# A change to a kernel

A Trainium2 kernel in raw Bass. Each change is traced through the code before it is run; then its result is given, and at the end why.

## The inputs

From the reference program:

~~~python
kernel_name = 'mk_flamingo_gated_d1_seqx_r4_f6b77b'
~~~

The reference program's inputs, by name, type and shape:

~~~text
x: float32 [8, 256, 512]
ctx_2048: float32 [8, 256, 512]
mask_SxS2_bc0: bool [256, 256]
mask_BxS2_bk0: bool [8, 256]
g_xattn: float32 [1]
g_ffn: float32 [1]
L0_xattn_Wq: float32 [512, 512]
L0_xattn_bq: float32 [512]
L0_xattn_Wk: float32 [128, 512]
L0_xattn_bk: float32 [128]
L0_xattn_Wv: float32 [128, 512]
L0_xattn_bv: float32 [128]
L0_xattn_Wo: float32 [512, 512]
L0_xattn_bo: float32 [512]
L0_ffn_gate: float32 [8, 512]
L0_ffn_expert_bias: float32 [8]
L0_ffn_w1: float32 [8, 256, 512]
L0_ffn_w2: float32 [8, 512, 256]
L0_ffn_w3: float32 [8, 256, 512]
L0_ffn_shared_w1: float32 [256, 512]
L0_ffn_shared_w2: float32 [512, 256]
L0_ffn_shared_w3: float32 [256, 512]
~~~

## The kernel

This version passes the check below. Parts that the changes do not touch are left out, as marked.

~~~python
from contextlib import ExitStack
import concourse.bass as bass
from concourse import mybir
ALU = mybir.AluOpType
ACT = mybir.ActivationFunctionType
AX_X = mybir.AxisListType.X
F32 = mybir.dt.float32
F32R = mybir.dt.float32r
BF16 = mybir.dt.bfloat16
U8 = mybir.dt.uint8
I32 = mybir.dt.int32
P = 128
B = 8
L = 256
D = 512
NT = L // P
DC = D // P
H = 32
HD = D // H
G = 8
R = H // G
CH = 4
E = 8
HID = 256
HC = HID // P
TILES = B * NT
UNITS = 32
# ... lines 28 to 32 left out
SPLIT = 6
SEQS = (SPLIT, B - SPLIT)
CAP = SPLIT * L
REGION = CAP + P
SPARE = E - 1
PHASE_ROWS = E * REGION + P
ROWS = 2 * PHASE_ROWS
# ... lines 40 to 46 stand in the diff
TAIL = [(0, "MT3"), (30, "W0"), (31, "W1")]
TAIL2 = [(1, "X0"), (2, "X1"), (4, "H0"), (5, "H1"), (6, "G"), (8, "D0"), (9, "D1"), (18, "R")]
END = [(0, "MT3"), (24, "W0"), (25, "W1")]
END2 = [(1, "X0"), (2, "X1"), (4, "H0"), (5, "H1"), (6, "G"), (8, "D0"), (9, "D1"), (15, "R")]
LAST2 = [(0, "X0"), (1, "X1"), (2, "G"), (7, "R")]
AFTER = ["H0", "H1", "D0", "D1"]
ROUTE, ROUTED = 18, 4
END_UNITS = 26
FIRST_SLOT = 17
# ... lines 56 to 64 stand in the diff
    at, rate = (9, 2) if attn else (9, 3) if prev else (4, 6)
    first = (u - at) * rate
    return range(max(first, 0), max(min(first + rate, ROUTE), 0))
def items(attn, nxt, prev, old):
# ... lines 69 to 72 left out
def batch_of(b, u, name):
    at = (u, name)
    return b if at in MAXT else b - 1 if at in TAIL + END else b - 2 if at in TAIL2 + END2 + LAST2 else b + 1
def hold(eng, met, *waits):
    waits = [(s, n) for s, n in waits if not (isinstance(n, int) and n <= 0)]
    if all(isinstance(n, int) for _, n in waits):
# ... lines 79 to 87 left out
def build(nc, x, ctxT, bc_mask, bc_maskT, pad_mask, g_xattn, g_ffn, WqT, bq, WkT, bk, WvT, bv, WoT, bo,
          gateT, expert_bias, w13T, w2T, s1T, s2T, s3T, ident_in, out):
    with ExitStack() as ctx:
        def sb(name, shape, dt=F32):
            return ctx.enter_context(nc.sbuf_tensor(name, shape, dt))
        def shared(name, shape, dt, later, later_shape, later_dt):
            with nc.sbuf_tensor(name, shape, dt) as first:
                pass
            return first, sb(later, later_shape, later_dt)
        def sem(name):
            return ctx.enter_context(nc.semaphore(name))
        def dram(name, shape, dt=F32):
            return nc.dram_tensor(name, shape, dt).ap()
        q_d = dram("q_d", (B, CH, P, 3, L))
        k_d = dram("k_d", (B, G, HD + 1, 3, L))
        a_d = dram("a_d", (B, G, 32, CH * L))
# ... lines 104 to 110 stand in the diff
        probs = sb("probs", [P, 8, 2 * L])
        room = sb("room", [P, 2, NT * D])
        c_raw = room[:, 0].rearrange("p (c q) -> p c q", c=DC)
# ... lines 114 to 126 left out
        NG = 4
        qst, yb = shared("qst", [P, CH, 8, L], F32R, "yb", [P, TILES, D], F32)
        kst, back = shared("kst", [P, CH, 2, L], F32R, "back", [P, NG, 2, D], BF16)
# ... lines 130 to 140 left out
        x_row = sb("x_row", [P, NT, ROW])
# ... lines 142 to 181 left out
        both = sb("both", [P, NT, E], BF16)
        score = sb("score", [P, NT, 2])
        m1 = sb("m1", [P, NT])
        down = sb("down", [P, NT, E])
        earlier = sb("earlier", [P, P], BF16)
        ones = sb("ones", [P, P], BF16)
        start = sb("start", [P, 2, E])
        base = sb("base", [P, E])
# ... lines 190 to 196 stand in the diff
            spans.append(spans[-1] + n)
            at = kv[:, spans[-2]:spans[-1]]
            return at if dt is F32 else at.bitcast(dt)
        zeros = table(ROW)
        tens, jobs, below = table(EACH), table(JOBS[0]), table(E * E)
        got, n_of, tiles_to, step = table(E), table(E), table(E), table(E)
# ... lines 203 to 209 stand in the diff
        flat = room[:, :, :].rearrange("p a n -> p (a n)")
        NX, NEAR = 8, 4
# ... lines 212 to 224 stand in the diff
            return xr_near[:, k] if k < NEAR else xr_far[:, k - NEAR]
        def k_staged(b):
            return k_first if isinstance(b, int) and b == 0 else k_sg
        ps1 = [ctx.enter_context(nc.psum_tensor(f"ps1_{i}", [P, 2, L], F32)) for i in range(2)]
        ps2 = [ctx.enter_context(nc.psum_tensor(f"ps2_{i}", [P, 2, L], F32)) for i in range(2)]
        psa = [ctx.enter_context(nc.psum_tensor(f"psa_{i}", [P, 512], F32)) for i in range(2)]
# ... lines 231 to 233 left out
        ps_h, ps_o = ps1, [ps[:, :, :].rearrange("p a q -> p (a q)") for ps in ps2]
# ... lines 235 to 265 left out
        s_p2 = sem("s_p2")
# ... lines 267 to 284 left out
        s_xbf = sem("s_xbf")
        s_xhi = sem("s_xhi")
        s_eg = sem("s_eg")
        s_rt = sem("s_rt")
        s_pos = sem("s_pos")
        s_here = sem("s_here")
        s_tail = sem("s_tail")
        s_sent = [sem(f"s_sent{i}") for i in range(2)]
        s_zero = sem("s_zero")
        s_iota = sem("s_iota")
        s_kvz = sem("s_kvz")
# ... lines 296 to 301 stand in the diff
        s_yw = sem("s_yw")
        s_yb = sem("s_yb")
        s_tin = [sem(f"s_tin{i}") for i in range(NX)]
        s_xT = sem("s_xT")
        s_xTc = sem("s_xTc")
        s_up = sem("s_up")
        s_sl = sem("s_sl")
        s_hid = sem("s_hid")
# ... lines 310 to 312 left out
        s_res = sem("s_res")
        s_og = [sem(f"s_og{i}") for i in range(NO)]
        s_back = [sem(f"s_back{i}") for i in range(NG)]
# ... lines 316 to 335 left out
        def wait(eng, s, n):
            if isinstance(n, int) and n <= 0:
                return
            eng.wait_ge(s, n)
# ... lines 340 to 344 left out
        N_ITEMS = BASE + N_FULL * (B - 3) + N_7 + N_8 + len(LAST2)
        late = {name: N_ITEMS + k for k, name in enumerate(AFTER)}
        def phase(k):
            return int(k >= JOBS[0])
# ... lines 349 to 352 left out
        def landed(eng, sems, n):
            for i, one in enumerate(sems):
                eng.wait_ge(one, 16 * len(range(i, n, len(sems))))
# ... lines 356 to 367 left out
        def numbered(attn, nxt, prev, old, base):
# ... lines 369 to 371 left out
            at = {u: [name for v, name in order if v == u] for u in range(UNITS)}
# ... lines 373 to 375 left out
        def _(sp):
# ... lines 377 to 393 left out
            def ready(*waits):
                hold(sp, (s_const, 16 * N_CONST), *waits)
# ... lines 396 to 441 left out
            def load_r(b, h):
                ready((s_rw, b * 64 + 32 * h + 32), (s_ln2, b * LN2))
                sp.dma_start(f(a_lo[:, 2 * h:2 * h + 2, :].rearrange("p c q -> p (c q)")),
                             r_d[b, h].unsqueeze(1).broadcast_to([G, HD, 2 * L])).then_inc(s_rr[h], 16)
            def load_residual(b):
                ready((s_yw, b * 16))
                if isinstance(b, int) and b == 0:
                    sp.wait_ge(s_cprep, 5)
                sp.dma_start(x2[:, :, :], x[b].rearrange("t p d -> p t d")).then_inc(s_xr, 16)
            def store_y(b, idx):
# ... lines 452 to 461 stand in the diff
                return sp.value_load(job_tile[p][0:1, at:at + 1], min_val=0, max_val=ROWS // P - 1)
            def tile_in(k):
                if k == 0:
                    sp.wait_ge(s_spare, 32)
                    sp.wait_ge(s_vtmp, B)
                    sp.wait_ge(s_kw, 32 * B)
                    for i in range(2):
                        sp.wait_ge(s_qw[i], 64 * B)
# ... lines 470 to 486 stand in the diff
            def step(s):
                if s == 0:
                    sp.wait_ge(s_pv, B * G)
# ... lines 490 to 495 stand in the diff
                if 0 <= s - FIRST_SUM - 2 < SPLIT * NT:
                    store_out(s - FIRST_SUM - 2)
            def prepare(nb, idx, par):
# ... lines 499 to 509 left out
            def body(b, attn, nxt, prev, old, base, par0):
                idx, _, at = numbered(attn, nxt, prev, old, base)
                for u in range(units(attn, prev)):
# ... lines 513 to 557 left out
                    if isinstance(b, int) and b == B and u == 12:
                        for k in range(NEAR):
                            tile_in(k)
                    if slot(b, u) is not None:
                        step(slot(b, u))
# ... lines 563 to 568 stand in the diff
            for s, n in ((s_kw, 32 * B), (s_rw, 64 * B),
                         (s_qw[0], 64 * B), (s_qw[1], 64 * B), (s_aw[0], 32 * B), (s_aw[1], 32 * B)):
                sp.wait_ge(s, n)
        @block.gpsimd
        def _(pool):
            pool.memset(mhalf[:, :], -0.5).then_inc(s_prep, 1)
            pool.memset(mx[:, :, :], 0.0).then_inc(s_prep, 1)
            def routing_constants():
                pool.memset(ones[:, :], 1.0).then_inc(s_iota, 1)
                pool.memset(earlier[:, :], 1.0).then_inc(s_iota, 1)
                pool.wait_ge(s_iota, 2)
                pool.affine_select(earlier[:, :], earlier[:, :], pattern=[[1, P]], base=0, channel_multiplier=-1,
                                   compare_op=ALU.is_gt, fill=0.0).then_inc(s_iota, 1)
                pool.iota(start[:, :, :], pattern=[[PHASE_ROWS, 2], [REGION, E]], base=0, channel_multiplier=0,
# ... lines 583 to 622 stand in the diff
                    if c or k:
                        pool.wait_ge(s_rows, 4 * c + k)
                    pool.memset(tile.bitcast(F32), value).then_inc(s_rows, 1)
            def ready(*waits):
                hold(pool, (s_prep, 4 + E), *waits)
# ... lines 628 to 632 left out
            def deviation2(b, t):
                pool.wait_ge(s_ln2, b * LN2 + 3 * t + 3)
                pool.tensor_tensor(rs2[:, t:t + 1], ve2[:, t:t + 1], mhalf[:, 0:1], ALU.pow).then_inc(s_rs2, 1)
            def values(b, c, idx):
# ... lines 637 to 639 left out
                ready(*waits)
# ... lines 641 to 643 left out
            def normalise(b, h):
                pool.wait_ge(s_rr[h], b * 16 + 16)
                pool.wait_ge(s_ar[h], b * 16 + 16)
                half = a_dn[:, 2 * h:2 * h + 2, :]
                pool.tensor_tensor(half, half, a_lo[:, 2 * h:2 * h + 2, :].bitcast(F32), ALU.mult).then_inc(s_an, 1)
# ... lines 649 to 652 left out
            def residual_bias(b):
                pool.wait_ge(s_xr, b * 16 + 16)
                if isinstance(b, int) and b == 0:
                    pool.wait_ge(s_cprep, 4)
                pool.tensor_tensor(x2[:, :, :], x2[:, :, :], tgbo[:, :].unsqueeze(1).broadcast_to([P, NT, D]), ALU.add)\
                    .then_inc(s_xrb, 1)
            def down_weights(b, which):
# ... lines 660 to 667 stand in the diff
            def body(b, attn, nxt, prev, old, base, par0):
                idx, _, at = numbered(attn, nxt, prev, old, base)
                if isinstance(b, int) and b == B - 1:
                    table_constants()
                    pool.wait_ge(s_free, base)
# ... lines 673 to 682 left out
                if attn:
                    values(b, 3, None)
# ... lines 685 to 707 stand in the diff
                    pool.wait_ge(s_wlo, N_W[2])
                    for e in range(FIRST_W13):
                        pool.dma_start(w13[:, e], w13T[e]).then_inc(s_w13, 16)
                if attn and nxt and old:
                    one = bass.ds(b + (FIRST_W13 - 2), 1)
                    pool.dma_start(w13[:, one].rearrange("p o c n -> p (o c) n"),
                                   w13T[one].rearrange("o p (c n) -> p (o c) n", c=DC)).then_inc(s_w13, 16)
            def prepare(nb, idx, par):
# ... lines 716 to 729 left out
                for e in range(E):
                    pool.memset(down[:, :, e:e + 1], float(E - e)).then_inc(s_prep, 1)
                routing_constants()
# ... lines 733 to 740 stand in the diff
            masks = [(m_u8[:, 0], bc_mask.rearrange("(t p) k -> p t k", p=P)),
                     (row0, bc_mask[0].partition_broadcast(P)), (pad_u8[:, :], pad_mask),
# ... lines 743 to 754 left out
            def item(name, b, n, par, idx, bank=None):
                m = bank or psm[par]
                if name in ("T0", "T1"):
                    t = int(name[1])
                    act.wait_ge(s_item, n + 1)
                    act.activation(x_hi[:, :, t * P:t * P + P], m[:, :].rearrange("p (c q) -> p c q", c=DC), ACT.Copy)\
                        .then_inc(s_thi, 1)
                elif name == "K":
                    act.wait_ge(s_item, n + 1)
                    wait(act, s_qw[1], b * 64)
                    act.activation(k_staged(b)[:, hi, :], m[:, 0:L], ACT.Identity, bias=bk_c[:, 0:1]).then_inc(s_khi, 1)
                elif name[0] == "Q":
                    c = int(name[1])
                    act.wait_ge(s_item, n + 1)
                    wait(act, s_qw[c % 2], b * 64 + 32 * (c // 2))
                    if c == 1 and k_staged(b) is k_sg:
                        act.wait_ge(s_kw, b * 32 + 32)
                    act.activation(q_sg[:, c % 2, hi, :], m[:, 0:L], ACT.Identity, bias=bq_c[:, c:c + 1])\
                        .then_inc(s_qhi, 1)
                elif name[0] == "X":
                    t = int(name[1])
                    act.wait_ge(s_xn2, b * NT + t + 1)
                    wait(act, s_sent[1], b * 16 * NT)
                    act.activation(x_row[:, t, 0:D // 2].bitcast(BF16), x_n[:, t, :], ACT.Copy).then_inc(s_xbf, 1)
                    act.wait_ge(s_item, n + 1)
                    act.activation(x_hi[:, :, t * P:t * P + P], m[:, :].rearrange("p (c q) -> p c q", c=DC), ACT.Copy)\
                        .then_inc(s_xhi, 1)
                    if isinstance(b, int) and b == B - 1:
                        act.activation(twin[:, t, 0:D // 2].bitcast(BF16), x_n[:, t, :], ACT.Copy).then_inc(s_twin, 1)
                elif name[0] == "H":
                    h = int(name[1])
                    act.wait_ge(s_item, n + 1)
                    act.activation(s_g[:, h, :], m[:, 0:L], ACT.Tanh, scale=0.5).then_inc(s_silu, 1)
            def exps(b, v):
                act.wait_ge(s_p2, b * UNITS + v + 1)
                wait(act, s_pv, b * G + (v - 8) // 4 + 1)
                if isinstance(b, int) and b == 0 and v == 0:
                    act.wait_ge(s_kw, 32)
                act.activation(probs[:, v % 8, :], ps2[v % 2][:, :, :].rearrange("p h q -> p (h q)"), ACT.Exp,
                               scale=HD ** -0.5).then_inc(s_exp, 1)
# ... lines 795 to 815 stand in the diff
                wait(act, s_den[(g // 2) % 2], b * 64 + 32 * (g // 4))
                act.activation(a_sb[:, (g // 2) % 2, g % 2, :], psa[g % 2][:, 0:L], ACT.Copy).then_inc(s_aev, 1)
# ... lines 818 to 824 left out
            def body(b, attn, nxt, prev, old, base, par0):
                idx, par, at = numbered(attn, nxt, prev, old, base)
                for u in range(units(attn, prev)):
# ... lines 828 to 837 left out
                    if u == (7 if prev else 3) and old:
                        act.wait_ge(s_free, idx["G"] + 1)
                        act.activation(eg[:, :, :], lg[:, :, :], ACT.Exp, scale=-1.0).then_inc(s_eg, 1)
# ... lines 841 to 845 left out
                    if attn if v >= 0 else prev:
                        exps(b if v >= 0 else b - 1, v % UNITS)
                    w = v - 6
                    if w % 4 == 0 and (attn if w >= 0 else prev):
                        values_out(b if w >= 0 else b - 1, w % UNITS // 4)
# ... lines 851 to 858 stand in the diff
        def _(dve):
            def stats1(nb, t):
# ... lines 861 to 863 left out
                if t == NT - 1:
# ... lines 865 to 872 left out
                    dve.tensor_scalar(ve1[:, :], mv1[:, :, 1], EPS, None, ALU.add).then_inc(s_ln1, 1)
            def norm1(nb, t):
                dve.wait_ge(s_rs1, nb + 1)
                dve.tensor_scalar(x_n[:, t, :], x_n[:, t, :], mv1[:, t, 0:1], rs1[:, t:t + 1],
                                  ALU.subtract, ALU.mult).then_inc(s_xn1, 1)
# ... lines 878 to 883 left out
            dve.tensor_tensor(unlike, m_u8[:, 0], row0.unsqueeze(1).broadcast_to([P, NT, L]), ALU.not_equal).then_inc(s_same, 1)
            dve.wait_ge(s_same, 2)
            dve.tensor_reduce(differs[:, :], unlike, mybir.AxisListType.XY, ALU.max).then_inc(s_same, 1)
            def padding():
                dve.wait_ge(s_count, 1)
                dve.tensor_copy(general[:, :], psa[0][0:B, 0:1]).then_inc(s_same, 1)
                dve.tensor_scalar(same[:, :], psa[0][0:B, 0:1], 0.0, None, ALU.is_equal).then_inc(s_same, 1)
                dve.wait_ge(s_same, 5)
                dve.scalar_tensor_tensor(pad01, row0[0:B], same[:, 0:1], pad_u8[:, :], ALU.mult, ALU.max).then_inc(s_same, 1)
                dve.wait_ge(s_same, 6)
                dve.tensor_scalar(pad_f[:, :], pad01, MASKED, None, ALU.mult).then_inc(s_cprep, 1)
            def constants():
                dve.tensor_scalar(mneg[:, :, :], m_u8[:, 0], MASKED, None, ALU.mult).then_inc(s_cprep, 1)
                dve.tensor_scalar(mnegT[:, :, :], m_u8[:, 1], MASKED, None, ALU.mult).then_inc(s_cprep, 1)
                dve.wait_ge(s_gate, 1)
                dve.tensor_scalar(tgbo[:, :], tgbo[:, :], gates[:, 0:1], None, ALU.mult).then_inc(s_cprep, 1)
                dve.tensor_copy(ident_b[:, :], ident[:, :]).then_inc(s_cprep, 1)
            def norm2_stats(b, t, n):
# ... lines 902 to 906 left out
                dve.tensor_scalar(ve2[:, t:t + 1], mv2[:, t, 1:2], EPS, None, ALU.add).then_inc(s_ln2, 1)
            def norm2(b, t):
                dve.wait_ge(s_rs2, b * NT + t + 1)
                dve.tensor_scalar(x_n[:, t, :], x2[:, t, :], mv2[:, t, 0:1], rs2[:, t:t + 1],
                                  ALU.subtract, ALU.mult).then_inc(s_xn2, 1)
            def route(b, which):
# ... lines 913 to 926 left out
                steps += [lambda: dve.scalar_tensor_tensor(sel[:, :, :], oh[:, :, 0], MASKED, sel[:, :, :],
                                                           ALU.mult, ALU.add)]
                steps += best(1)
                steps += [lambda: dve.tensor_tensor(both[:, :, :], oh[:, :, 0], oh[:, :, 1], ALU.add),
# ... lines 931 to 937 stand in the diff
                        dve.wait_ge(s_eg, b + 1)
                    else:
                        dve.wait_ge(s_rt, b * ROUTE + n)
                    steps[n]().then_inc(s_rt, 1)
# ... lines 942 to 948 stand in the diff
                                  base[:, :].unsqueeze(1).broadcast_to([P, NT, E]), ALU.add).then_inc(s_pos, 1)
                dve.wait_ge(s_pos, b * ROUTED + 1)
                dve.tensor_tensor(base[:, :], m[:, NT * E:NT * E + E], base[:, :], ALU.add).then_inc(s_free, 1)
                dve.wait_ge(s_rt, b * ROUTE + ROUTE)
                dve.tensor_tensor(cand[:, :, :, :], oh[:, :, :, :], row[:, :, :].unsqueeze(2).broadcast_to([P, NT, 2, E]),
                                  ALU.mult).then_inc(s_pos, 1)
                dve.wait_ge(s_pos, b * ROUTED + 2)
# ... lines 956 to 979 stand in the diff
                                                   tens.unsqueeze(1).broadcast_to([P, E, EACH]), ALU.is_gt),
                         lambda: dve.tensor_reduce(n_of, many, AX_X, ALU.add),
                         lambda: dve.tensor_tensor(pairs, n_of.unsqueeze(1).broadcast_to([P, E, E]),
                                                   below.rearrange("p (i e) -> p i e", i=E), ALU.mult),
                         lambda: dve.tensor_reduce(tiles_to, pairs, AX_X, ALU.add),
                         lambda: dve.tensor_scalar(step, n_of, -1.0, float(REGION // P), ALU.mult, ALU.add),
                         lambda: dve.tensor_tensor(after, jobs[:, 0:n].unsqueeze(2).broadcast_to([P, n, E]),
                                                   tiles_to.unsqueeze(1).broadcast_to([P, n, E]), ALU.is_ge),
                         lambda: dve.tensor_reduce(job_sum[:, 0:n], after[:, :, 0:E - 1], AX_X, ALU.add),
                         lambda: dve.tensor_copy(job_expert[p], job_sum[:, 0:n]),
                         lambda: dve.tensor_tensor(after, after, step.unsqueeze(1).broadcast_to([P, n, E]), ALU.mult),
                         lambda: dve.tensor_reduce(job_sum[:, 0:n], after, AX_X, ALU.add),
# ... lines 992 to 1010 stand in the diff
                    dve.wait_ge(s_table, TABLE)
                    dve.tensor_copy(base[:, :], start[:, 1]).then_inc(s_table, 1)
# ... lines 1013 to 1020 stand in the diff
                dve.tensor_copy(xT[:, k % 2], ps_x).then_inc(s_xTc, 1)
            def turned(k):
                dve.wait_ge(s_hT, k + 1)
                wait(dve, s_dn, k - 1)
                dve.tensor_copy(hidT[:, k % 2], ps_t).then_inc(s_hTc, 1)
            def combine(i):
                dve.wait_ge(s_both, i + 1)
                if i < TILES - NT:
                    dve.wait_ge(s_yb, 16 * (i // 4) + 16)
                else:
                    dve.wait_ge(s_free, late["D1"] + 1)
# ... lines 1032 to 1045 left out
            def half_low(b, h):
                dve.wait_ge(s_ghi, b * HC + h + 1)
                dve.tensor_tensor(g_lo[:, h, :], s_g[:, h, :], g_hi[:, h, :].bitcast(F32), ALU.subtract)\
                    .then_inc(s_glo, 1)
            def item(name, b, n, par, bank=None):
# ... lines 1051 to 1056 left out
                elif name == "K":
                    dve.wait_ge(s_khi, b + 1)
                    dve.scalar_tensor_tensor(k_staged(b)[:, lo, :], m[:, 0:L], bk_c[:, 0:1], k_staged(b)[:, hi, :].bitcast(F32),
                                             ALU.add, ALU.subtract).then_inc(s_free, 1)
                elif name[0] == "Q":
                    dve.wait_ge(s_qhi, b * CH + k + 1)
                    dve.scalar_tensor_tensor(q_sg[:, k % 2, lo, :], m[:, 0:L], bq_c[:, k:k + 1],
                                             q_sg[:, k % 2, hi, :].bitcast(F32),
                                             ALU.add, ALU.subtract).then_inc(s_free, 1)
                elif name[0] == "V":
                    dve.wait_ge(s_item, n + 1)
                    wait(dve, s_vst, b * CH)
# ... lines 1069 to 1087 left out
                elif name[0] == "G":
                    dve.wait_ge(s_item, n + 1)
                    both = m[:, 0:2 * NT * E].rearrange("p (t h e) -> p t h e", t=NT, h=2)
# ... lines 1091 to 1098 left out
                elif name[0] == "D":
                    dve.wait_ge(s_item, n + 1)
                    dve.scalar_tensor_tensor(x2[:, k, :], m[:, :], gates[:, 1:2], x2[:, k, :],
                                             ALU.mult, ALU.add).then_inc(s_free, 1)
# ... lines 1103 to 1115 left out
            def body(b, attn, nxt, prev, old, base, par0):
                idx, par, at = numbered(attn, nxt, prev, old, base)
                for u in range(units(attn, prev)):
                    if slot(b, u) is not None:
                        step_of(slot(b, u))
                    if attn:
                        g, w = u // 4, u % 4
                        c = g // 2
                        dve.wait_ge(s_p1, b * UNITS + u + 1)
# ... lines 1125 to 1133 left out
                    if u in (4, 19 if attn else 18) and prev:
# ... lines 1135 to 1137 left out
                        wait(dve, s_rw, b * 64 - 128 + 32 * h + 32)
# ... lines 1139 to 1147 left out
                            norm2_stats(b - 1, int(name[1]), idx[name])
                    if old:
                        route(b - 2, route_at(u, attn, prev))
# ... lines 1151 to 1167 stand in the diff
            for i in range(SPLIT * NT, TILES):
                combine(i)
        @block.tensor
        def _(pe):
# ... lines 1172 to 1185 left out
            def item(name, b, n, par, idx, bank=None):
                m = bank or psm[par]
                wait(pe, s_free, n - 1)
# ... lines 1189 to 1203 left out
                elif name == "R":
                    if isinstance(b, int) and b == 0:
                        pe.wait_ge(s_iota, 5)
                    pe.wait_ge(s_rt, b * ROUTE + 15)
                    for t in range(NT):
                        at = t * E
# ... lines 1210 to 1212 left out
                    at = NT * E
# ... lines 1214 to 1226 left out
                elif name[0] == "G":
                    pe.wait_ge(s_free, idx["X1"] + 1)
                    for t in range(NT):
                        at = 2 * t * E
# ... lines 1231 to 1274 left out
            def pv(b, g):
# ... lines 1276 to 1278 left out
                wait(pe, s_aev, b * G + g - 1)
# ... lines 1280 to 1286 left out
            def turn_in(k):
                pe.wait_ge(s_tin[k % NX], 16 * (k // NX) + 16)
# ... lines 1289 to 1291 left out
                wait(pe, s_xTc, k)
# ... lines 1293 to 1295 left out
                last.then_inc(s_xT, 1)
            def expert(k):
                p = phase(k)
                if k in (0, JOBS[0]):
                    pe.wait_ge(s_table, (TABLE + 1) * p + LISTED)
                at = k - p * JOBS[0]
                return pe.value_load(job_expert[p][0:1, at:at + 1], min_val=0, max_val=E - 1)
            def products(k, e):
                if k == 0:
                    pe.wait_ge(s_mx, B * UNITS)
                    pe.wait_ge(s_w13, 16 * E)
                pe.wait_ge(s_xTc, k + 1)
                wait(pe, s_hid, k - 1)
# ... lines 1309 to 1312 left out
            def turn(k):
                pe.wait_ge(s_hid, k + 1)
                wait(pe, s_hTc, k)
# ... lines 1316 to 1318 left out
            def down_again(k, e):
                if k == 0:
                    pe.wait_ge(s_exp, B * UNITS)
                    pe.wait_ge(s_w2, 16 * E)
                pe.wait_ge(s_hTc, k + 1)
                wait(pe, s_res, k - 1)
                for c in range(HC):
# ... lines 1326 to 1332 stand in the diff
                for k in range(2):
                    last = pe.matmul(psm[i % 2][:, :], ident_b[:, :], back[:, i % NG, k], start=(k == 0), stop=(k == 1))
                last.then_inc(s_both, 1)
            def prepare(nb, idx, par):
                pe.wait_ge(s_ident, 16)
                for name in FIRST:
                    if name == "K":
                        pe.wait_ge(s_wkv, 32)
                    if name == "Q0":
                        pe.wait_ge(s_same, 3)
                        pe.matmul(psa[0][0:B, 0:1], ones_b[:, :], differs[:, :], start=True, stop=True).then_inc(s_count, 1)
                        pe.wait_ge(s_wlo, N_W[0])
                    item(name, nb, idx[name], idx[name] % 2, idx)
            def program(masked):
                experts = {}
                def step(s):
# ... lines 1349 to 1356 left out
                    if s + 1 < NJ:
                        experts[s + 1] = expert(s + 1)
                    if 0 <= s - 1 < NJ:
# ... lines 1360 to 1368 stand in the diff
                    idx, par, at = numbered(attn, nxt, prev, old, base)
                    for u in range(units(attn, prev)):
                        if isinstance(b, int) and b == 1 and u == UNITS - 1:
# ... lines 1372 to 1397 left out
            rows = pe.value_load(general[0:1, 0:1], min_val=0, max_val=P)
# ... lines 1399 to 1443 left out
~~~

## The check

Each version is built for the chip and then run in the instruction-level simulator with its race detector on. The run must end, and the outputs must be finite and agree with the reference within bounds. A version can fail by a data race, a semaphore race, a deadlock, NaN or inf, wrong values, a read of memory that it has not written, or a refusal by the build. The simulator fills memory that was never written with NaN and refuses most reads of bytes that still belong to an earlier tile. The race detector takes semaphore waits and drains, with what follows from them, as order. Queue order serves between TensorE's matmuls and transposes, except in the row-tile case below; on another engine it does not order a compute instruction's write after an earlier compute instruction's read, whatever the distance. It also counts as data races, when nothing orders them, two engines on one PSUM bank and 32-partition quadrant, reads included; two matmuls from different row tiles of one tiling mode into one bank and quadrant; and two Pool instructions in which different Q7 cores both read or both write the same 16 partitions, the cores being counted from each operand's start partition. A wait on an engine's compute instruction covers its earlier compute instructions. Most reads of SBUF or PSUM bytes last written under another tensor's name are refused, padding included.

## Change 1, to the kernel above

~~~diff
--- before.py
+++ after.py
@@ -40,7 +40,10 @@
 EACH = CAP // P
 JOBS = tuple(n * L * 2 // P + SPARE for n in SEQS)
 NJ = sum(JOBS)
-ROW = D // 2 + 1
+SPILL = 2 * TILES * P
+NOWHERE = float(SPILL + NJ * P)
+SCORE, DEST = D // 2, D // 2 + 1
+ROW = D // 2 + 2
 FIRST = ["T0", "T1", "K", "Q0", "Q1", "Q2", "Q3", "V"]
 PREP = [(10, "K"), (11, "T0"), (12, "T1"), (14, "Q0"), (17, "Q1"), (20, "Q2"), (22, "Q3"), (25, "V")]
 MAXT = [(8, "MT0"), (16, "MT1"), (24, "MT2")]
@@ -56,9 +59,11 @@
 SLOTS = END_UNITS - FIRST_SLOT + UNITS
 STEPS = NJ + 4
 FIRST_SUM = JOBS[0] + 6
+SEND_AT = 14
+PADS_AT = 18
 Y_AT = (14, 18, 22, FIRST_SUM)
 FIRST_W13 = 3
-TABLE, LISTED = 18, 14
+TABLE = LISTED = 14
 def units(attn, prev):
     return UNITS if attn or not prev else END_UNITS
 def route_at(u, attn, prev):
@@ -104,7 +109,7 @@
         r_d = dram("r_d", (B, 2, G, 2 * L))
         y_d = dram("y_d", (P, TILES, D))
         xg_d = dram("xg_d", (ROWS, ROW))
-        og_d = [dram(f"og{i}_d", (n * P, D), BF16) for i, n in enumerate(JOBS)]
+        og_d = dram("og_d", (SPILL + NJ * P, D), BF16)
         gates = sb("gates", [P, 2])
         ident_b = sb("ident_b", [P, P], BF16)
         w13 = sb("w13", [P, E, DC, 2 * HID], BF16)
@@ -190,7 +195,9 @@
         row = sb("row", [P, NT, E])
         spot = sb("spot", [P, NT, 2])
         here = sb("here", [P, NT, 2], I32)
-        where = sb("where", [P, TILES, 2])
+        token = sb("token", [P, NT])
+        lane = sb("lane", [P, 1])
+        to = sb("to", [P, 6], I32)
         kv = Wkv[:, :, :].rearrange("p w n -> p (w n)")
         spans = [0]
         def table(n, dt=F32):
@@ -203,7 +210,6 @@
         rows_end = table(E, I32)
         job_expert = [table(n, I32) for n in JOBS]
         job_tile = [table(n, I32) for n in JOBS]
-        there = table(2 * TILES, I32).rearrange("p (t k) -> p t k", t=TILES)
         job_sum = table(JOBS[0])
         work = table(JOBS[0] * E)
         assert spans[-1] <= 2 * DC * P, spans
@@ -212,13 +218,13 @@
         xr_near = flat[:, 0:NEAR * ROW].rearrange("p (k n) -> p k n", k=NEAR)
         xT = flat[:, 1152:1152 + D].bitcast(BF16).rearrange("p (k c q) -> p k c q", k=2, c=DC)
         hid = flat[:, 1664:1664 + HID].bitcast(BF16).rearrange("p (k n) -> p k n", k=2)
-        NO = 3
+        NO = 6
         pf = probs[:, :, :].rearrange("p a n -> p (a n)")
         up = pf[:, 0:2 * HID].rearrange("p (k n) -> p k n", k=2)
         hidT = pf[:, 512:512 + HID].bitcast(BF16).rearrange("p (k c q) -> p k c q", k=2, c=HC)
-        o_row = pf[:, 1024:1024 + NO * D // 2].bitcast(BF16).rearrange("p (k n) -> p k n", k=NO)
-        twin = pf[:, 2048:2048 + NT * ROW].rearrange("p (t n) -> p t n", t=NT)
-        xr_far = pf[:, 2564:2564 + (NX - NEAR) * ROW].rearrange("p (k n) -> p k n", k=NX - NEAR)
+        o_row = pf[:, 768:768 + NO * D // 2].bitcast(BF16).rearrange("p (k n) -> p k n", k=NO)
+        twin = pf[:, 2304:2304 + NT * ROW].rearrange("p (t n) -> p t n", t=NT)
+        xr_far = pf[:, 2820:2820 + (NX - NEAR) * ROW].rearrange("p (k n) -> p k n", k=NX - NEAR)
         k_first = pf[:, 0:2 * L].bitcast(F32R).rearrange("p (h q) -> p h q", h=2)
         def rows_of(k):
             k = k % NX
@@ -296,6 +302,9 @@
         s_table = sem("s_table")
         s_spare = sem("s_spare")
         s_pads = sem("s_pads")
+        s_pad = sem("s_pad")
+        s_token = sem("s_token")
+        s_to = sem("s_to")
         s_twin = sem("s_twin")
         s_both = sem("s_both")
         s_w2 = sem("s_w2")
@@ -452,10 +461,14 @@
                 ready((s_free, idx["D1"] + 1))
                 sp.dma_start(y_d[:, bass.ds(b * NT, NT)], x2[:, :, :]).then_inc(s_yw, 16)
             def spare_rows():
-                sp.wait_ge(s_kvz, 1)
+                sp.wait_ge(s_kvz, 2)
                 for p in range(2):
                     first = p * PHASE_ROWS + E * REGION
                     sp.dma_start(xg_d[first:first + P], zeros).then_inc(s_spare, 16)
+            def pad(e):
+                sp.wait_ge(s_table, TABLE + 2)
+                end = sp.value_load(rows_end[0:1, e:e + 1], min_val=0, max_val=ROWS - P)
+                sp.dma_start(xg_d[bass.ds(end, P)], zeros).then_inc(s_pad, 16)
             def job(k):
                 p = phase(k)
                 at = k - p * JOBS[0]
@@ -470,17 +483,24 @@
                 if k in (0, JOBS[0]):
                     p = phase(k)
                     sp.wait_ge(s_table, (TABLE + 1) * p + LISTED)
-                    sp.wait_ge(s_pads, 16 * E * (p + 1))
+                    sp.wait_ge((s_pads, s_pad)[p], 16 * E)
                     for i in range(2):
                         sp.wait_ge(s_sent[i], 16 * NT * (SPLIT, B)[p])
                 wait(sp, s_xT, k - NX + 1)
-                wait(sp, s_hid, k - NX + 1)
+                wait(sp, s_to, k - NX + 1)
                 sp.dma_start(rows_of(k), xg_d.rearrange("(t p) n -> t p n", p=P)[job(k)]).then_inc(s_tin[k % NX], 16)
             def load_y(first, n):
                 sp.wait_ge(s_p2, B * UNITS)
                 sp.wait_ge(s_max, 64 * B)
                 sp.wait_ge(s_yw, 8 * (first + n))
                 sp.dma_start(yb[:, first:first + n], y_d[:, first:first + n]).then_inc(s_yb, 16)
+            def load_back(i):
+                if i in (0, SPLIT * NT):
+                    sp.wait_ge(s_p2, B * UNITS)
+                    landed(sp, s_og, NJ if i else JOBS[0])
+                wait(sp, s_both, i - NG + 1)
+                both = og_d[0:SPILL].rearrange("(k t p) d -> t p k d", k=2, t=TILES)
+                sp.dma_start(back[:, i % NG], both[i]).then_inc(s_back[i % NG], 16)
             def store_out(i):
                 sp.wait_ge(s_sum, i + 1)
                 sp.dma_start(out[i], yb[:, i]).then_inc(s_out, 16)
@@ -490,6 +510,10 @@
                 for k in range(NEAR, NJ):
                     if s == max(k - NX + 1, JOBS[0] - NEAR if k >= JOBS[0] else 0):
                         tile_in(k)
+                if 0 <= s - PADS_AT < E:
+                    pad(s - PADS_AT)
+                if 0 <= s - FIRST_SUM + 2 < SPLIT * NT:
+                    load_back(s - FIRST_SUM + 2)
                 if s in Y_AT:
                     first = 4 * Y_AT.index(s)
                     load_y(first, min(4, TILES - NT - first))
@@ -563,6 +587,8 @@
             passes(sp, body, prepare)
             for k in range(SLOTS, STEPS):
                 step(k)
+            for i in range(SPLIT * NT, TILES):
+                load_back(i)
             for i in range(STEPS - FIRST_SUM - 2, TILES):
                 store_out(i)
             sp.wait_ge(s_out, 16 * TILES)
@@ -583,40 +609,40 @@
                           allow_small_or_imprecise_dtypes=True).then_inc(s_iota, 1)
                 pool.iota(base[:, :], pattern=[[REGION, E]], base=0, channel_multiplier=0,
                           allow_small_or_imprecise_dtypes=True).then_inc(s_iota, 1)
+                pool.iota(token[:, :], pattern=[[P, NT]], base=0, channel_multiplier=1,
+                          allow_small_or_imprecise_dtypes=True).then_inc(s_iota, 1)
+                pool.iota(lane[:, :], pattern=[[0, 1]], base=0, channel_multiplier=1,
+                          allow_small_or_imprecise_dtypes=True).then_inc(s_iota, 1)
             def table_constants():
                 pool.wait_ge(s_vtmp, B)
                 pool.memset(zeros, 0.0).then_inc(s_kvz, 1)
+                pool.wait_ge(s_kvz, 1)
+                pool.memset(zeros[:, DEST:DEST + 1], NOWHERE).then_inc(s_kvz, 1)
                 pool.iota(tens, pattern=[[P, EACH]], base=0, channel_multiplier=0,
                           allow_small_or_imprecise_dtypes=True).then_inc(s_iota, 1)
                 pool.iota(jobs, pattern=[[1, JOBS[0]]], base=0, channel_multiplier=0,
                           allow_small_or_imprecise_dtypes=True).then_inc(s_iota, 1)
                 pool.memset(below, 1.0).then_inc(s_iota, 1)
-                pool.wait_ge(s_iota, 8)
+                pool.wait_ge(s_iota, 10)
                 pool.affine_select(below, below, pattern=[[1, E], [-1, E]], base=0, channel_multiplier=0,
                                    compare_op=ALU.is_ge, fill=0.0).then_inc(s_iota, 1)
-            def send(b, half):
+            def send(b, half, which=range(NT)):
                 last = isinstance(b, int) and b == B - 1
                 if half:
-                    ready((s_tail, b + 1))
+                    ready((s_tail, 2 * b + 2))
                     if last:
                         pool.wait_ge(s_twin, NT)
                 else:
-                    ready((s_pos, b * ROUTED + ROUTED), (s_rt, b * ROUTE + ROUTE), (s_xbf, b * NT + NT))
+                    ready((s_pos, b * ROUTED + ROUTED), (s_here, b + 1), (s_rt, b * ROUTE + ROUTE), (s_xbf, b * NT + NT))
                 rows = twin if last and half else x_row
-                for t in range(NT):
+                for t in which:
                     pool.indirect_dma_start(out=xg_d, out_offset=bass.IndirectOffsetOnAxis(ap=here[:, t, half:half + 1], axis=0),
                                             in_=rows[:, t, :], in_offset=None).then_inc(s_sent[half], 16)
-            def fetch(i):
-                if i == 0:
-                    pool.wait_ge(s_p2, B * UNITS)
-                if i in (0, SPLIT * NT):
-                    landed(pool, s_og, NJ if i else JOBS[0])
-                    pool.wait_ge(s_table, (2 * TABLE + 1) if i else TABLE)
-                wait(pool, s_both, i - NG + 1)
-                for k in range(2):
-                    pool.indirect_dma_start(out=back[:, i % NG, k], out_offset=None, in_=og_d[i // (SPLIT * NT)],
-                                            in_offset=bass.IndirectOffsetOnAxis(ap=there[:, i, k:k + 1], axis=0))\
-                        .then_inc(s_back[i % NG], 16)
+            def scatter(k):
+                pool.wait_ge(s_to, k + 1)
+                pool.wait_ge(s_res, k + 1)
+                pool.indirect_dma_start(out=og_d, out_offset=bass.IndirectOffsetOnAxis(ap=to[:, k % NO:k % NO + 1], axis=0),
+                                        in_=o_row[:, k % NO], in_offset=None).then_inc(s_og[k % NO], 16)
             def rows(c):
                 tiles = ((qst[64:STACK, c], 0.0), (kst[64:STACK, c], 1.0), (qst[0:64, c], 1.0), (kst[0:64, c], 0.0))
                 for k, (tile, value) in enumerate(tiles):
@@ -660,8 +686,9 @@
                 if isinstance(b, int) and b == B - 1:
                     for e in which:
                         pool.dma_start(w2[:, e], w2T[e]).then_inc(s_w2, 16)
-            def pads(p):
-                pool.wait_ge(s_table, (TABLE + 1) * p + 1)
+            def pads():
+                pool.wait_ge(s_table, 1)
+                pool.wait_ge(s_kvz, 2)
                 for e in range(E):
                     end = pool.value_load(rows_end[0:1, e:e + 1], min_val=0, max_val=ROWS - P)
                     pool.dma_start(xg_d[bass.ds(end, P)], zeros).then_inc(s_pads, 16)
@@ -685,23 +712,27 @@
                 down_weights(b, (4,))
                 if prev:
                     residual_bias(b - 1)
-                if old:
+                if old and prev:
                     send(b - 2, 0)
                 down_weights(b, (5,))
                 if prev:
                     normalise(b - 1, 1)
                     low_values(b - 1, 1)
                 down_weights(b, (6,))
+                if isinstance(b, int) and b == B:
+                    for k in range(3):
+                        scatter(k)
                 if nxt:
                     values(b + 1, 0, idx)
-                if old:
+                if old and prev:
                     send(b - 2, 1)
                 down_weights(b, (7,))
-                if isinstance(b, int) and b in (B - 1, B + 1):
-                    pads(b // B)
-                if prev:
-                    deviation2(b - 1, 0)
-                    deviation2(b - 1, 1)
+                if isinstance(b, int) and b == B - 1:
+                    pads()
+                for t in range(NT if prev else 0):
+                    if isinstance(b, int) and b == B:
+                        scatter(3 + t)
+                    deviation2(b - 1, t)
                 if nxt:
                     values(b + 1, 1, None)
                 if isinstance(b, int) and b == 1:
@@ -733,8 +764,13 @@
                 values(nb, 0, idx)
                 values(nb, 1, None)
             passes(pool, body, prepare)
-            for i in range(TILES):
-                fetch(i)
+            for k in range(3 + NT, SEND_AT):
+                scatter(k)
+            for n in range(2 * NT):
+                send(B - 1, n // NT, (n % NT,))
+                scatter(SEND_AT + n)
+            for k in range(SEND_AT + 2 * NT, NJ):
+                scatter(k)
         @block.scalar
         def _(act):
             act.dma_start(ident[:, :], ident_in).then_inc(s_ident, 16)
@@ -795,21 +831,16 @@
             def silu(k):
                 act.wait_ge(s_up, k + 1)
                 wait(act, s_hid, k - 1)
-                act.activation(up[:, k % 2], ps_h[k % 2][:, 0, :], ACT.Silu, scale=rows_of(k)[:, ROW - 1:ROW]).then_inc(s_sl, 1)
+                act.activation(up[:, k % 2], ps_h[k % 2][:, 0, :], ACT.Silu, scale=rows_of(k)[:, SCORE:SCORE + 1]).then_inc(s_sl, 1)
             def result(k):
                 act.wait_ge(s_dn, k + 1)
                 wait(act, s_og[k % NO], 16 * (k // NO))
                 act.activation(o_row[:, k % NO], ps_o[k % 2], ACT.Copy).then_inc(s_res, 1)
-            def tile_out(k):
-                act.wait_ge(s_res, k + 1)
-                at = k - phase(k) * JOBS[0]
-                act.dma_start(og_d[phase(k)][at * P:at * P + P], o_row[:, k % NO]).then_inc(s_og[k % NO], 16)
             def step(s):
                 if s < NJ:
                     silu(s)
                 if 0 <= s - 2 < NJ:
                     result(s - 2)
-                    tile_out(s - 2)
             def values_out(b, g):
                 act.wait_ge(s_pv, b * G + g + 1)
                 wait(act, s_aw[(g // 2) % 2], b * 32 + 16 * (g // 4))
@@ -851,8 +882,8 @@
             passes(act, body, prepare)
             for k in range(SLOTS, STEPS):
                 step(k)
-            for h in range(HC):
-                item(f"H{h}", B - 1, late[f"H{h}"], 0, late, psa[h])
+                if k in (NJ, NJ + 1):
+                    item(f"H{k - NJ}", B - 1, late[f"H{k - NJ}"], 0, late, psa[k - NJ])
             for h in range(HC):
                 half_high(B - 1, h, late[f"H{h}"])
         @block.vector
@@ -931,7 +962,7 @@
                           lambda: dve.tensor_tensor(cand[:, :, :, :], oh[:, :, :, :],
                                                     sg[:, :, :].unsqueeze(2).broadcast_to([P, NT, 2, E]), ALU.mult),
                           lambda: dve.tensor_reduce(score[:, :, :], cand[:, :, :, :], AX_X, ALU.add),
-                          lambda: dve.tensor_copy(x_row[:, :, ROW - 1:ROW], score[:, :, 0:1])]
+                          lambda: dve.tensor_copy(x_row[:, :, SCORE:SCORE + 1], score[:, :, 0:1])]
                 assert len(steps) == ROUTE
                 for n in which:
                     if n == 0:
@@ -942,7 +973,7 @@
             def place(b, n, m):
                 dve.wait_ge(s_item, n + 1)
                 if isinstance(b, int) and b == 0:
-                    dve.wait_ge(s_iota, 5)
+                    dve.wait_ge(s_iota, 6)
                 if isinstance(b, int) and b == SPLIT:
                     dve.wait_ge(s_table, TABLE + 1)
                 dve.tensor_tensor(row[:, :, :], m[:, 0:NT * E].rearrange("p (t e) -> p t e", t=NT),
@@ -956,24 +987,24 @@
                 dve.tensor_reduce(spot[:, :, :], cand[:, :, :, :], AX_X, ALU.add).then_inc(s_pos, 1)
                 dve.wait_ge(s_pos, b * ROUTED + 3)
                 dve.tensor_copy(here[:, :, :], spot[:, :, :]).then_inc(s_pos, 1)
-                first = isinstance(b, int) and b >= SPLIT
-                dve.tensor_scalar(where[:, bass.ds(b * NT, NT)], spot[:, :, :], -float(first * PHASE_ROWS), None, ALU.add)\
-                    .then_inc(s_here, 1)
+                wait(dve, s_token, b)
+                dve.tensor_copy(x_row[:, :, DEST:DEST + 1], token[:, :].unsqueeze(2)).then_inc(s_here, 1)
             def second_scores(b):
                 if isinstance(b, int) and b == B - 1:
                     dve.wait_ge(s_rt, b * ROUTE + ROUTE)
-                    dve.tensor_copy(twin[:, :, ROW - 1:ROW], score[:, :, 1:2]).then_inc(s_tail, 1)
-                    return
-                dve.wait_ge(s_sent[0], b * 16 * NT + 16 * NT)
-                dve.tensor_copy(x_row[:, :, ROW - 1:ROW], score[:, :, 1:2]).then_inc(s_tail, 1)
+                    rows = twin
+                else:
+                    dve.wait_ge(s_sent[0], b * 16 * NT + 16 * NT)
+                    rows = x_row
+                dve.tensor_copy(rows[:, :, SCORE:SCORE + 1], score[:, :, 1:2]).then_inc(s_tail, 1)
+                dve.tensor_scalar(rows[:, :, DEST:DEST + 1], token[:, :].unsqueeze(2), float(TILES * P), None, ALU.add)\
+                    .then_inc(s_tail, 1)
+                dve.tensor_scalar(token[:, :], token[:, :], float(NT * P), None, ALU.add).then_inc(s_token, 1)
             def tabulate(p, which):
                 n = JOBS[p]
                 many = work[:, 0:E * EACH].rearrange("p (e k) -> p e k", e=E)
                 pairs = work[:, 0:E * E].rearrange("p (i e) -> p i e", i=E)
                 after = work[:, 0:n * E].rearrange("p (j e) -> p j e", e=E)
-                at, m = p * SPLIT * NT, NT * SEQS[p]
-                mine = where[:, at:at + m].rearrange("p t k -> p (t k)")
-                above = work[:, 0:2 * m * (E - 1)].rearrange("p (j e) -> p j e", e=E - 1)
                 steps = [lambda: dve.tensor_copy(rows_end, base[:, :]),
                          lambda: dve.tensor_tensor(got, base[:, :], start[:, p], ALU.subtract),
                          lambda: dve.tensor_tensor(many, got.unsqueeze(2).broadcast_to([P, E, EACH]),
@@ -992,19 +1023,12 @@
                          lambda: dve.scalar_tensor_tensor(job_sum[:, 0:n], jobs[:, 0:n], float(p * PHASE_ROWS // P), job_sum[:, 0:n],
                                                           ALU.add, ALU.add),
                          lambda: dve.tensor_scalar(job_tile[p], job_sum[:, 0:n], float((p * PHASE_ROWS + E * REGION) // P), None,
-                                                   ALU.min),
-                         lambda: dve.tensor_tensor(above, mine.unsqueeze(2).broadcast_to([P, 2 * m, E - 1]),
-                                                   start[:, 0, 1:E].unsqueeze(1).broadcast_to([P, 2 * m, E - 1]), ALU.is_ge),
-                         lambda: dve.tensor_tensor(above, above, step[:, 0:E - 1].unsqueeze(1).broadcast_to([P, 2 * m, E - 1]),
-                                                   ALU.mult),
-                         lambda: dve.tensor_reduce(job_sum[:, 0:2 * m], above, AX_X, ALU.add),
-                         lambda: dve.scalar_tensor_tensor(there[:, at:at + m].rearrange("p t k -> p (t k)"), job_sum[:, 0:2 * m],
-                                                          -float(P), mine, ALU.mult, ALU.add)]
+                                                   ALU.min)]
                 assert len(steps) == TABLE
                 for k in which:
                     if k == 0:
-                        dve.wait_ge(s_iota, 9)
-                        dve.wait_ge(s_here, (SPLIT, B)[p])
+                        dve.wait_ge(s_iota, 11)
+                        dve.wait_ge(s_pos, ROUTED * (SPLIT, B)[p])
                     dve.wait_ge(s_table, (TABLE + 1) * p + k)
                     steps[k]().then_inc(s_table, 1)
                 if not p and which[-1] == TABLE - 1:
@@ -1013,8 +1037,11 @@
             def gated(k):
                 dve.wait_ge(s_sl, k + 1)
                 wait(dve, s_hT, k - 1)
-                dve.scalar_tensor_tensor(hid[:, k % 2], ps_h[k % 2][:, 1, :], rows_of(k)[:, ROW - 1:ROW], up[:, k % 2],
+                dve.scalar_tensor_tensor(hid[:, k % 2], ps_h[k % 2][:, 1, :], rows_of(k)[:, SCORE:SCORE + 1], up[:, k % 2],
                                          ALU.mult, ALU.mult).then_inc(s_hid, 1)
+                wait(dve, s_og[k % NO], 16 * (k // NO))
+                dve.scalar_tensor_tensor(to[:, k % NO:k % NO + 1], lane[:, :], float(SPILL + k * P), rows_of(k)[:, DEST:DEST + 1],
+                                         ALU.add, ALU.min).then_inc(s_to, 1)
             def turned_in(k):
                 dve.wait_ge(s_xT, k + 1)
                 wait(dve, s_up, k - 1)
@@ -1151,17 +1178,16 @@
                     if old and u == (26 if attn else 20 if prev else 7):
                         second_scores(b - 2)
                     for p, (of, at_u) in enumerate(((B - 1, 21), (B + 1, 8))):
-                        if isinstance(b, int) and b == of and at_u <= u < at_u + TABLE // 3:
-                            tabulate(p, range(3 * (u - at_u), 3 * (u - at_u) + 3))
+                        if isinstance(b, int) and b == of and at_u <= u < at_u + (TABLE + 2) // 3:
+                            tabulate(p, range(3 * (u - at_u), min(3 * (u - at_u) + 3, TABLE)))
                     if u == units(attn, prev) - 1 and prev:
                         norm2(b - 1, 0)
             passes(dve, body, prepare)
             for k in range(SLOTS, STEPS):
-                if k == NJ + 2:
-                    for h in range(HC):
-                        item(f"H{h}", B - 1, late[f"H{h}"], 0, psa[h])
-                    for h in range(HC):
-                        half_low(B - 1, h)
+                if k in (NJ + 1, NJ + 2):
+                    h = k - NJ - 1
+                    item(f"H{h}", B - 1, late[f"H{h}"], 0, psa[h])
+                    half_low(B - 1, h)
                 step_of(k)
             for t in range(NT):
                 item(f"D{t}", B - 1, late[f"D{t}"], 0, psa[t])
@@ -1326,7 +1352,7 @@
                     last = pe.matmul(ps_o[k % 2], hidT[:, k % 2, c, :], w2[:, e, c, :], start=(c == 0), stop=(c == HC - 1))
                 last.then_inc(s_dn, 1)
             def sums(i):
-                pe.wait_ge(s_back[i % NG], 32 * (i // NG) + 32)
+                pe.wait_ge(s_back[i % NG], 16 * (i // NG) + 16)
                 if i == 0:
                     pe.wait_ge(s_free, N_ITEMS)
                 wait(pe, s_sum, i - 1)
@@ -1360,9 +1386,8 @@
                         turn(s - 1)
                     if 0 <= s - 2 < NJ:
                         down_again(s - 2, experts[s - 2])
-                    if s == NJ + 1:
-                        for h in range(HC):
-                            item(f"H{h}", B - 1, late[f"H{h}"], 0, late, psa[h])
+                    if s in (NJ, NJ + 1):
+                        item(f"H{s - NJ}", B - 1, late[f"H{s - NJ}"], 0, late, psa[s - NJ])
                     if 0 <= s - FIRST_SUM < SPLIT * NT:
                         sums(s - FIRST_SUM)
                 def body(b, attn, nxt, prev, old, base, par0):
~~~

### Trace

1. Hunks in order.
- Constants: `SPILL`, `NOWHERE`, `SCORE`, `DEST`, `ROW` +1; `SEND_AT`, `PADS_AT`; `TABLE = LISTED = 14`.
- `og_d` becomes one DRAM tensor of `SPILL + NJ * P` rows.
- `where` goes; `token`, `lane`, `to` come; `there` goes.
- `NO` 6; `o_row`, `twin`, `xr_far` move within `probs`. New semaphores `s_pad`, `s_token`, `s_to`.
- SP: `spare_rows` waits `s_kvz` 2; `pad(e)`; `tile_in` waits `s_to`; `load_back` replaces the Pool gather.
- Pool: two iotas, NOWHERE memset, `send` per tile, `scatter(k)`, phase 1 pads removed, new tail.
- ACT: scale from `SCORE`, `tile_out` removed, H items split over steps.
- DVE: `place` writes `DEST`, `second_scores` writes `DEST` and advances `token`, `tabulate` loses four steps, `gated` writes `to`.
- PE: `sums` counts 16, H items split.

2. Sizes. `JOBS` = 6·256·2/128+7 = 31 and 2·256·2/128+7 = 15, so `NJ` = 46. `SPILL` = 4096 and `NOWHERE` = 4096+46·128 = 9984. The table spans are 258+12+31+64+32+8+46+46+31+248 = 776, within 1024. In `pf`: `hidT` ends at 768, `o_row` 768 to 2304, `twin` 2304 to 2820, `xr_far` 2820 to 3852, within 4096. `xr_near` ends at 1032, below `xT` at 1152. No overlap.

3. Scatter indices. `to` = min(lane + 4096 + k·128, DEST). A real row has DEST below 4096, and token ids 0 to 2047 plus 2048 for the second choice are unique. A pad row has 9984, so the min picks 4096 + k·128 + lane; the last is 4096+5760+127 = 9983, in bounds and unique. Values are exact in fp32.

4. Does every row read by a job carry a written DEST? `zeros` gets 0.0, then `pool.wait_ge(s_kvz, 1)`, then NOWHERE. `pads`, `pad` (after `s_table` 16, which follows `s_kvz` through the earlier `pads`/`spare_rows` on the chain) and `spare_rows` copy it. Real rows receive DEST in `place` under `s_here`, and `send` waits `(s_here, b + 1)`. For half 1, `s_tail` is incremented twice per batch and the wait is 2b+2. These reads have writers.

5. `gated` and its ring. `wait(dve, s_og[k % NO], 16 * (k // NO))` precedes the overwrite of `to`: k = 6 waits 16 on ring 0, set by scatter(0). `result(6)` waits the same. `scatter(k)` waits `s_to` and `s_res`. Only one scatter per ring entry is in flight, so 16 per turn is unambiguous. `tile_in` now waits `s_to` k-7, and that DVE instruction comes after `s_sl`, so ACT's scale read is finished as well. Closed.

6. Could Pool stall the phase change? Body B has scatter 0 to 2 before `send(6, 1)`, then scatter 3 and 4 around `deviation2`. `scatter(4)` needs `s_res` 5, made at step 6, unit 23; DVE's `norm2` at unit 25 needs `deviation2(7, 0)`, which sits after scatter(3). Step 8 at unit 25 needs `result(6)`, thus scatter(0), already out. At the tail, send(B-1) is interleaved with scatter 14 to 17, while SP first demands all sends at s = 27. No cycle appears on the printed lines.

7. x_row's new column. Can `place(b)` overwrite DEST while `send(b-1, 1)` still reads? `place` waits for route b, which starts from `s_eg`; ACT's X item, earlier in that chain, waits `s_sent[1]` at b·32. Ordered. `second_scores` waits `s_sent[0]` before rewriting `x_row` columns. Ordered too.

8. `token` itself. Its readers and writers are all DVE after the iota. The printed lines of `second_scores`:
`dve.tensor_scalar(rows[:, :, DEST:DEST + 1], token[:, :].unsqueeze(2), float(TILES * P), None, ALU.add).then_inc(s_tail, 1)`
then directly
`dve.tensor_scalar(token[:, :], token[:, :], float(NT * P), None, ALU.add).then_inc(s_token, 1)`.
The first reads `token` [P, 2]; the second writes the same bytes. Is there a wait between them? No line waits on `s_tail` on DVE there; `s_tail` is waited only by Pool's `send`, which DVE does not wait on before the token write.

9. Does something else order that pair? The waits before the first instruction are `s_sent[0]` for b < 7, or `s_rt` for b = 7. Both are satisfied before the first instruction issues and say nothing about its completion. The check states that queue order on an engine other than TensorE does not order a write after an earlier read, whatever the distance. The Trainium skill's Vector page likewise says that the pipeline DRAIN is not a visibility fence between two Vector instructions. The surrounding code acts on this: in `place`, `row` is computed from `base`, then `dve.wait_ge(s_pos, b * ROUTED + 1)` precedes the rewrite of `base`. The `token` rewrite lacks the counterpart.

10. First trip: b = 0 in body 2. The iota gives token = lane and lane+128; the read makes 2048+lane, and the rewrite makes 256+lane. Values come out as intended, but the read/write pair is unordered. A middle trip, b = 4, has the same pair. At b = 7 the branch waits only `s_rt`, and the pair on `twin` is equally bare. The later `wait(dve, s_token, b)` in `place` covers only the next read after the write.

11. The other read of `token`, in `place`, is covered for b < 7, because `send(b, 0)` waits `s_here` and `second_scores` waits `s_sent[0]`. That side closes.

12. Remaining places. `load_back(i)` for phase 0 reads `og_d` rows below 4096 while phase 1 scatters write the same tensor through run-time indices; the rows differ by token, and a detector taking the indirect write as the whole tensor would object as well. H items: ACT reads `psa[0]` in step NJ, DVE at NJ+1, with waits on `s_item` and `s_silu`. `s_back` now gains one DMA of 16 per turn, matching `sums`.

13. Weighing: numbers, rings and space hold. The unordered write after read on `token`, between neighbouring DVE instructions in `second_scores`, is met on every schedule and already in the first old batch; the `og_d` overlap is only possible. The forecast is a data race report.

Verdict before the run: it fails with a data race (chance of passing: 6 in 100).

### Result

The version passed the check. It also gave the right result on a Trainium2 chip.

## Why change 1 passed

A near version failed with a data race:

~~~text
RaceCondition: Single-core race (core 0)
WRITE(og_d) without proper synchronization with prior op WRITE(og_d) that updates s_og4 to 32, but this WRITE only waited on s_og4 >= 16. Both are SDMA packets (numbered per (queue, engine) ring, over the whole run, in the order their producers registered them): prior is packet #62 on SWDGE queue 0 (qPoolDynamic) engine 4; current is packet #64 on SWDGE queue 0 (qPoolDynamic) engine 0: different SDMA engines of one queue, and nothing but a waited semaphore orders packets across engines. Remedy: wait the earlier DMA's semaphore before issuing the later one, or keep every packet of one destinati [cut]
[cut]
~~~

From that version to this one (the hunks that bear on the fault; 8 others are left out):

~~~diff
--- before.py
+++ after.py
@@ -41,7 +41,8 @@
 JOBS = tuple(n * L * 2 // P + SPARE for n in SEQS)
 NJ = sum(JOBS)
+SPILL = 2 * TILES * P
+NOWHERE = float(SPILL + NJ * P)
 SCORE, DEST = D // 2, D // 2 + 1
 ROW = D // 2 + 2
-SPILL = 2 * TILES * P
 FIRST = ["T0", "T1", "K", "Q0", "Q1", "Q2", "Q3", "V"]
 PREP = [(10, "K"), (11, "T0"), (12, "T1"), (14, "Q0"), (17, "Q1"), (20, "Q2"), (22, "Q3"), (25, "V")]
@@ -110,5 +110,5 @@
         y_d = dram("y_d", (P, TILES, D))
         xg_d = dram("xg_d", (ROWS, ROW))
-        og_d = dram("og_d", (SPILL + P, D), BF16)
+        og_d = dram("og_d", (SPILL + NJ * P, D), BF16)
         gates = sb("gates", [P, 2])
         ident_b = sb("ident_b", [P, P], BF16)
@@ -197,4 +197,6 @@
         here = sb("here", [P, NT, 2], I32)
         token = sb("token", [P, NT])
+        lane = sb("lane", [P, 1])
+        to = sb("to", [P, 6], I32)
         kv = Wkv[:, :, :].rearrange("p w n -> p (w n)")
         spans = [0]
@@ -608,9 +612,11 @@
                 pool.iota(token[:, :], pattern=[[P, NT]], base=0, channel_multiplier=1,
                           allow_small_or_imprecise_dtypes=True).then_inc(s_iota, 1)
+                pool.iota(lane[:, :], pattern=[[0, 1]], base=0, channel_multiplier=1,
+                          allow_small_or_imprecise_dtypes=True).then_inc(s_iota, 1)
             def table_constants():
                 pool.wait_ge(s_vtmp, B)
                 pool.memset(zeros, 0.0).then_inc(s_kvz, 1)
                 pool.wait_ge(s_kvz, 1)
-                pool.iota(zeros[:, DEST:DEST + 1].bitcast(I32), pattern=[[0, 1]], base=SPILL, channel_multiplier=1).then_inc(s_kvz, 1)
+                pool.memset(zeros[:, DEST:DEST + 1], NOWHERE).then_inc(s_kvz, 1)
                 pool.iota(tens, pattern=[[P, EACH]], base=0, channel_multiplier=0,
                           allow_small_or_imprecise_dtypes=True).then_inc(s_iota, 1)
@@ -634,7 +640,7 @@
                                             in_=rows[:, t, :], in_offset=None).then_inc(s_sent[half], 16)
             def scatter(k):
+                pool.wait_ge(s_to, k + 1)
                 pool.wait_ge(s_res, k + 1)
-                to = rows_of(k)[:, DEST:DEST + 1].bitcast(I32)
-                pool.indirect_dma_start(out=og_d, out_offset=bass.IndirectOffsetOnAxis(ap=to, axis=0),
+                pool.indirect_dma_start(out=og_d, out_offset=bass.IndirectOffsetOnAxis(ap=to[:, k % NO:k % NO + 1], axis=0),
                                         in_=o_row[:, k % NO], in_offset=None).then_inc(s_og[k % NO], 16)
             def rows(c):
@@ -992,5 +998,5 @@
                     rows = x_row
                 dve.tensor_copy(rows[:, :, SCORE:SCORE + 1], score[:, :, 1:2]).then_inc(s_tail, 1)
-                dve.tensor_scalar(rows[:, :, DEST:DEST + 1].bitcast(I32), token[:, :].unsqueeze(2), float(TILES * P), None, ALU.add)\
+                dve.tensor_scalar(rows[:, :, DEST:DEST + 1], token[:, :].unsqueeze(2), float(TILES * P), None, ALU.add)\
                     .then_inc(s_tail, 1)
                 dve.tensor_scalar(token[:, :], token[:, :], float(NT * P), None, ALU.add).then_inc(s_token, 1)
@@ -1034,4 +1040,7 @@
                 dve.scalar_tensor_tensor(hid[:, k % 2], ps_h[k % 2][:, 1, :], rows_of(k)[:, SCORE:SCORE + 1], up[:, k % 2],
                                          ALU.mult, ALU.mult).then_inc(s_hid, 1)
+                wait(dve, s_og[k % NO], 16 * (k // NO))
+                dve.scalar_tensor_tensor(to[:, k % NO:k % NO + 1], lane[:, :], float(SPILL + k * P), rows_of(k)[:, DEST:DEST + 1],
+                                         ALU.add, ALU.min).then_inc(s_to, 1)
             def turned_in(k):
                 dve.wait_ge(s_xT, k + 1)
~~~

The riskiest new access is the indirect write to `og_d`. Scatters rotate over six semaphores, and `scatter(k)` does not wait for `scatter(k - 1)` to land. The DMA page of the Trainium skill says that only a completion semaphore orders DMAs, so overlapping scatters must name different rows.

`lane + SPILL + k * P`, taken with `ALU.min` against `DEST`, ensures this. A real row keeps its unique number below 4096. A pad row holds `NOWHERE` = 9984, so it goes to 4096 + 128k + lane, which belongs to job k alone. `og_d` has `SPILL + NJ * P` = 9984 rows to hold them.

The near version built pad destinations with `base=SPILL, channel_multiplier=1` and gave `og_d` only `SPILL + P` rows. Pads of different jobs therefore shared 128 rows. The message reports two writes of `og_d`, the earlier raising `s_og4` to 32 while the later had waited only for 16. With `NO = 6`, as in the passing version, that increment belongs to `scatter(10)`; the later write is a later scatter, which the message does not name.

The `token` rewrite that the trace blamed stood unchanged in the near version, whose message names `og_d`, and the passing run accepted it. The printed lines do not show why the detector accepts that pair, given the stated rule on a write after a read.

The trace in hindsight. Step 9 went wrong. It made the stated queue-order rule decisive for `dve.tensor_scalar(token[:, :], token[:, :], float(NT * P), None, ALU.add)` and cited the DRAIN warning in support. The Vector page measures stale data for a read after a write; here a write follows a read, so that page did not support the finding. The rewrite also reads `token` element by element before writing it, behind the earlier read on a queue that a skill page calls strict FIFO. That the chip is safe for this reason is an inference; the stated checker rule alone did point to a race, and the pass contradicts that application of it.

Step 3 found the deciding property, unique indices, but did not connect it to scatters of different ring entries in flight together. Step 5 counted one scatter per entry and stopped there. Step 11 closed only b < 7: at b = 7 no printed wait covers the read in `place` before the rewrite either. Step 12's possible objection to `load_back` did not occur; the phase 0 loads read rows of tokens that no phase 1 scatter names, and the pad rows lie at `SPILL` and above.

To carry over. When indirect DMAs rotate over several semaphores and pad rows have dummy destinations, check that the dummies are distinct across all DMAs that may be in flight, as well as inside one. Do not carry a measured read-after-write warning over to a write after a read.
